# A change to a kernel

A Trainium2 kernel in raw Bass. Each change is traced through the code before it is run; then its result is given, and at the end why.

## The inputs

The reference program's inputs, by name, type and shape:

~~~text
x: float32 [8, 512, 256]
ctx_1024: float32 [8, 512, 256]
L0_xattn_Wq: float32 [256, 256]
L0_xattn_bq: float32 [256]
L0_xattn_Wk: float32 [256, 256]
L0_xattn_bk: float32 [256]
L0_xattn_Wv: float32 [256, 256]
L0_xattn_bv: float32 [256]
L0_xattn_Wo: float32 [256, 256]
L0_xattn_bo: float32 [256]
L0_ffn_W1: float32 [8, 1024, 256]
L0_ffn_b1: float32 [8, 1024]
L0_ffn_W2: float32 [8, 256, 1024]
L0_ffn_b2: float32 [8, 256]
~~~

## The kernel

This version passes the check below. Parts that the changes do not touch are left out, as marked.

~~~python
from contextlib import ExitStack
import concourse.bass as bass
from concourse import mybir
F32 = mybir.dt.float32
F32R = mybir.dt.float32r
ALU = mybir.AluOpType
ACT = mybir.ActivationFunctionType
AX = mybir.AxisListType
P = 128
B = 8
S = 512
D = 256
H = 16
HD = D // H
INTER = 1024
C = S // P
F = D // P
OC = INTER // P
QUADS = H // 4
UNITS = QUADS * 16
LEAD = 28
# ... lines 22 to 25 left out
HALF = 64
KN, KS = HALF - 1, HALF
PAIRS = H // 2
NATS = 3
# ... lines 30 to 46 stand in the diff
LAST_YT_BANKS = (4, 5)
LAST_Z_BANKS = (0, 3, 7, 2)
def xattn_ffn(nc, x, ctxT, wqT, bq, wkT, bk, wvT, bv, woT, bo, w1, b1, w2T, b2, out):
    with ExitStack() as stack:
        def sb(name, shape, dt=F32):
            return stack.enter_context(nc.sbuf_tensor(name, shape, dt))
        def pb(name):
            return stack.enter_context(nc.psum_tensor(name, [P, S], F32))
        def sem(name):
            return stack.enter_context(nc.semaphore(name))
        ident = sb("ident", [P, P])
# ... lines 58 to 62 left out
        w_hi = sb("w_hi", [P, 4, F, D], F32R)
        w_lo = sb("w_lo", [P, 4, F, D], F32R)
# ... lines 65 to 69 left out
        ctx_hi = sb("ctx_hi", [P, F, S], F32R)
        ctx_lo = sb("ctx_lo", [P, F, S], F32R)
        ctx_in = sb("ctx_in", [P, F, S])
        normed = sb("normed", [P, C, D])
        normedT_hi = sb("normedT_hi", [P, F, S], F32R)
        normedT_lo = sb("normedT_lo", [P, F, S], F32R)
# ... lines 76 to 78 left out
        rstd = [sb(f"rstd{i}", [P, C]) for i in range(2)]
        shift = [sb(f"shift{i}", [P, C]) for i in range(2)]
        hi = sb("hi", [P, 2, 2, S], F32R)
        lo = sb("lo", [P, 2, 2, S], F32R)
        qs = sb("qs", [P, PAIRS, S], F32R)
# ... lines 84 to 90 stand in the diff
        even_sum = sb("even_sum", [P, S])
        pair_ctx = sb("pair_ctx", [P, S])
        odd_sum = sb("odd_sum", [P, S])
        sums = sb("sums", [P, 32])
        inv_small = sb("inv_small", [P, 32])
        inv_sum = sb("inv_sum", [P, S])
        attnT_hi = sb("attnT_hi", [P, 2, S], F32R)
        attnT_lo = sb("attnT_lo", [P, 2, S], F32R)
        y = sb("y", [P, C, D])
        w1_in = sb("w1_in", [P, OC, D])
        w2_in = sb("w2_in", [P, OC, D])
        b1_in = sb("b1_in", [P, OC])
# ... lines 103 to 109 stand in the diff
        w_in = probs[0][:, :, :].rearrange("p w (f d) -> p w f d", f=F)
        st_bank = [pb("st0"), pb("st1")]
        nat_bank = [pb(f"nat{i}") for i in range(NATS)]
        pv_bank = pb("pv")
        misc = [pb("misc0"), pb("misc1")]
# ... lines 115 to 119 left out
        ffn_loaded = sem("ffn_loaded")
# ... lines 121 to 130 left out
        act_set = sem("act_set")
        st_done = sem("st_done")
        nat_done = sem("nat_done")
        pv_done = sem("pv_done")
# ... lines 135 to 140 stand in the diff
        yT_done = sem("yT_done")
        z_done = sem("z_done")
        w21_done = sem("w21_done")
        exp_done = sem("exp_done")
        xT_ready = sem("xT_ready")
        yT_ready = sem("yT_ready")
# ... lines 147 to 151 left out
        w21_hi_ready = sem("w21_hi_ready")
        w_hi_ready = sem("w_hi_ready")
        w_ready = sem("w_ready")
        even_out = sem("even_out")
# ... lines 156 to 166 stand in the diff
        y_ready = sem("y_ready")
        out_ready = sem("out_ready")
# ... lines 169 to 172 left out
        norm_ready = [sem("xnorm_ready"), sem("ynorm_ready")]
        v_stacked = sem("v_stacked")
        attn_ready = sem("attn_ready")
        ctx_ready = sem("ctx_ready")
# ... lines 177 to 188 left out
        last_wo = sem("last_wo")
        last_y = sem("last_y")
# ... lines 191 to 199 stand in the diff
            if not post and FIRST_LEAD + 2 * u < u + LEAD:
                return [(b, FIRST_LEAD + 2 * u + i) for i in range(2)]
            n = u + LEAD
# ... lines 203 to 208 stand in the diff
            if not (isinstance(value, int) and value <= 0):
                eng.wait_ge(s, value)
        def wait_apart(eng, s, value):
            wait(eng, s, value)
            if not isinstance(value, int):
                eng.sem_inc(passed[eng.engine], 1)
# ... lines 215 to 223 left out
        def _(sp):
            def load_x(b):
                sp.dma_start(x_in[:, :, :], x[b].rearrange("(p c) d -> p c d", c=C)).then_inc(x_loaded, 16)
# ... lines 227 to 236 left out
            def stack_quad(b, g):
                wait_apart(sp, st_done, UNITS * (b - 1) + 16 * g + 16)
                rows = slice(64 * (g % 2), 64 * (g % 2) + 64)
                for which, dst in ((1, ks), (0, qs)):
                    wait_apart(sp, lo_ready, 4 * b + QK_ORDER.index((which, g // 2)) + 1)
                    for s, halves in enumerate(SLOTS):
                        src = (hi, lo)[halves[which]]
# ... lines 244 to 250 stand in the diff
                             max_hi[:, :].bitcast(F32)).then_inc(max_rows, 16)
            def store_out(b, half):
                wait_apart(sp, out_ready, 2 * b + half + 1)
                sp.dma_start(out[b].rearrange("(p c) d -> p c d", c=C)[:, 2 * half:2 * half + 2, :],
                             y[:, 2 * half:2 * half + 2, :]).then_inc(stored, 16)
            def gather_sums(b, pair):
                n = 2 * b + pair
                wait_apart(sp, even_out, n + 1)
                wait_apart(sp, odd_copied, n + 1)
                wait_apart(sp, recip_ready, n)
                sp.dma_start(sums[0:64, :], even_sum[16:P:32, :]).then_inc(sums_in, 16)
                sp.dma_start(sums[64:P, :], odd_sum[0:P:32, :]).then_inc(sums_in, 16)
# ... lines 263 to 269 left out
            def spread_inverse(b, pair):
                n = 2 * b + pair
                wait_apart(sp, inv_saved, 32 * n + 32)
                wait_apart(sp, attn_ready, n)
                sp.dma_start(inv_sum[:, :],
                             inv_dram.rearrange("j t s -> (j t) s").unsqueeze(1).to_broadcast([8, HD, S]))\
# ... lines 276 to 284 stand in the diff
                    wait_apart(sp, w21_done, 2 * b)
                    wait_apart(sp, b2_part_ready, b)
                    load_ffn(b)
# ... lines 288 to 312 stand in the diff
            load_x(0)
            load_ctx(0)
            load_w(WK, wkT, const_qk)
            sp.dma_start(bqk[:, 1, :], bk).then_inc(const_qk, 16)
            load_w(WQ, wqT, const_qk)
# ... lines 318 to 341 left out
        def _(pe):
            mm = nc.tensor.matmul
            def stay_warm(n, bank):
                for _ in range(n):
                    mm(misc[bank][:, 0:P], ones[:, :], ident[:, :], start=True, stop=True)
            def nat(b, n):
                g, c, (jj, jp) = n // 16, n % 16 // 4, NAT_HEADS[n % 4]
# ... lines 349 to 357 stand in the diff
                if u % 16 == 0:
                    wait(pe, max_rows, 16 * (4 * b + g + 1))
                wait(pe, exp_done, UNITS * b + u - (2 if not prep and u >= LAST_ST + 2 else 1))
                mm(st_of(u, prep)[:, :], ks[rows, 2 * g + jj, kc * P:(kc + 1) * P], qs[rows, 2 * g + jj, :],
                   start=True, stop=True).then_inc(st_done, 1)
            def pv(b, n):
# ... lines 364 to 372 left out
                for j in range(4):
                    last = mm(pv_bank[32 * j:32 * j + 32, :], vs[:, kc, 4 * g + j, :],
                              probs[n % 2][:, j, :], start=(kc == 0), stop=(kc == 3),
                              tile_position=(0, 32 * j), skip_group_check=True)
                last.then_inc(pv_done, 1)
            def product(dst, left, right, start=True, stop=True):
                for n, (i, j) in enumerate(((0, 0), (1, 0), (0, 1))):
                    last = mm(dst, left[i], right[j], start=start and n == 0, stop=stop and n == 2)
                return last
# ... lines 382 to 402 stand in the diff
                last = product(misc[bank][:, :], halves((w_hi, w_lo), ALL, w, f, slice(m * P, (m + 1) * P)),
# ... lines 404 to 412 stand in the diff
                                   halves((w_hi, w_lo), ALL, WV, f, ALL), start=(f == 0), stop=(f == F - 1))
                if c % 2:
                    last.then_inc(v_done, 1)
# ... lines 416 to 535 stand in the diff
                            pv(b - 1, 15)
                    jobs(b, u, post, prep)
# ... lines 538 to 540 left out
            pe.wait_ge(ctx_ready, 1)
# ... lines 542 to 550 left out
            for i in (2, 3):
                for f in range(F):
                    qk(0, i, FIRST_BANKS[i], f)
            pe.wait_ge(w_ready, 3)
            for c in range(C):
                v(0, c, 6 + c // 2)
            pe.wait_ge(lo_ready, 4)
# ... lines 558 to 568 stand in the diff
            pv(LAST, 15)
            pe.wait_ge(last_comb, 1)
            pe.wait_ge(exp_done, UNITS * B)
            for c in range(C):
                last = mm(misc[LAST_SUMS_BANK][:, 8 * c:8 * c + 8], odd_sum[:, c * P:(c + 1) * P],
# ... lines 574 to 588 stand in the diff
            for c in range(C):
                wo_part(misc[LAST_WO_BANKS[c]][:, 0:D], c, 1).then_inc(last_wo, 1)
            pe.wait_ge(b2_part_ready, B)
            pe.wait_ge(w21_ready, B)
# ... lines 593 to 608 left out
        def _(act):
# ... lines 610 to 615 left out
            def xT_copy(b, f, bank):
                wait(act, xT_done, 2 * b + f + 1)
                wait(act, z_done, 2 * (b - 2))
                wait(act, qk_done, 4 * b)
                act.activation(normedT_hi[:, f, :], misc[bank][:, :], ACT.Copy).then_inc(xT_hi, 1)
            def yT_copy(b, f, bank, prep):
                wait(act, yT_done, 2 * b + f + 1)
                wait(act, qk_done, 4 * (b + 2) if prep else 0)
                wait(act, z_done, 2 * b)
                act.activation(normedT_hi[:, f, :], misc[bank][:, :], ACT.Copy).then_inc(yT_hi, 1)
# ... lines 626 to 643 left out
            def odd_quad(b, pair):
                n = 2 * b + pair
                wait(act, pv_done, 16 * b + 8 * pair + 8)
                wait(act, sums_in, 32 * n)
                act.activation(odd_sum[:, :], pv_bank[:, :], ACT.Copy).then_inc(odd_copied, 1)
            def normalise(which, b, src, c0, c1):
                wait(act, rstd_ready[which], b + 1)
                for c in range(c0, c1):
                    act.activation(normed[:, c, :], src[:, c, :], ACT.Identity, bias=shift[which][:, c:c + 1],
                                   scale=rstd[which][:, c:c + 1]).then_inc(norm_ready[which], 1)
            def b2_copy(b):
# ... lines 655 to 670 stand in the diff
                wait(act, qk_done, 4 * b)
                act.activation(ctx_hi[:, :, :], ctx_in[:, :, :], ACT.Copy).then_inc(ctx_hi_ready, 1)
            def attn_split(b, pair):
                n = 2 * b + pair
                wait(act, divided, n + 1)
                wait(act, wo_done, 2 * b)
                act.activation(attnT_hi[:, pair, :], pair_ctx[:, :], ACT.Copy).then_inc(attn_hi_ready, 1)
            def turn(b, post, prep, load):
# ... lines 679 to 685 stand in the diff
                    if prep:
                        if u == 6:
                            wait(act, xT_done, 2 * (b + 1))
# ... lines 689 to 727 stand in the diff
            act.wait_ge(dve_set, 1)
            act.wait_ge(const_qk, CONSTS_QK)
            act.activation(w_hi[:, WK], w_in[:, WK], ACT.Copy).then_inc(w_hi_ready, 1)
            ctx_split(0)
            act.activation(w_hi[:, WQ], w_in[:, WQ], ACT.Copy, scale=SCALE).then_inc(w_hi_ready, 1)
            act.activation(bqk[:, 0, :], bq_in[:, :], ACT.Copy, scale=SCALE).then_inc(act_set, 1)
# ... lines 734 to 737 left out
            xT_copy(0, 1, 3)
            hi_half(0, 1, FIRST_BANKS[1])
            act.wait_ge(const_in, CONSTS)
            act.activation(w_hi[:, WV], w_in[:, WV], ACT.Copy).then_inc(w_hi_ready, 1)
# ... lines 742 to 748 stand in the diff
            ctx_split(1)
            turns(act, turn)
            w21_copy(LAST)
            attn_split(LAST, 1)
            act.wait_ge(yT_done, 2 * LAST)
# ... lines 754 to 757 left out
        def _(dve):
            def row_max(b, n):
                g = n // 16
                wait(dve, nat_done, UNITS * b + n + 1)
# ... lines 762 to 774 stand in the diff
                    dve.bn_stats(stats[which][:, c, :], src[:, c, :]).then_inc(stat_done[which], 1)
            def aggregate(which, b):
                wait(dve, stat_done[which], 4 * b + 4)
                wait_apart(dve, norm_ready[which], 4 * b)
                for c in range(C):
                    dve.bn_aggr(mean_var[which][:, c, :], stats[which][:, c, :]).then_inc(aggr_done[which], 1)
            def lo_half(b, i, bank):
                which, m = QK_ORDER[i]
# ... lines 783 to 786 left out
            def rest(dst, src, hi_part, done):
                dve.tensor_tensor(dst, src, hi_part.bitcast(F32), ALU.subtract).then_inc(done, 1)
            def xT_rest(b, f, bank):
                wait(dve, xT_hi, 2 * b + f + 1)
                wait(dve, qk_done, 4 * b)
                wait(dve, z_done, 2 * (b - 2))
                rest(normedT_lo[:, f, :], misc[bank][:, :], normedT_hi[:, f, :], xT_ready)
            def yT_rest(b, f, bank, prep):
                wait(dve, yT_hi, 2 * b + f + 1)
                wait(dve, qk_done, 4 * (b + 2) if prep else 0)
                wait(dve, z_done, 2 * b)
                rest(normedT_lo[:, f, :], misc[bank][:, :], normedT_hi[:, f, :], yT_ready)
# ... lines 799 to 806 stand in the diff
                                         w_hi[:, w].bitcast(F32), ALU.mult, ALU.subtract).then_inc(w_ready, 1)
            def v_copy(b, half, bank):
                wait(dve, v_done, 2 * b + half + 1)
                wait(dve, v_stacked, 4 * b)
                dve.tensor_tensor(v_nat[:, 2 * half:2 * half + 2, :],
                                  misc[bank][:, :].rearrange("p (c d) -> p c d", c=2), bv_all[:, :, :].to_broadcast([P, 2, D]),
                                  ALU.add).then_inc(v_ready, 1)
            def odd_quad(b, pair):
                n = 2 * b + pair
                wait(dve, odd_copied, n + 1)
                wait(dve, even_masked, n + 1)
                wait(dve, attn_ready, n)
                dve.scalar_tensor_tensor(pair_ctx[:, :], pv_bank[:, :], half_hi[:, 0:1], even_ctx[:, :],
                                         ALU.mult, ALU.add).then_inc(odd_out, 1)
# ... lines 821 to 825 left out
            def y_half(b, half, bank):
# ... lines 827 to 833 left out
            def out_half(b, half, bank):
                wait(dve, z_done, 2 * b + half + 1)
                wait(dve, yb_ready, b + 1)
                dve.tensor_tensor(y[:, 2 * half:2 * half + 2, :],
                                  misc[bank][:, :].rearrange("p (c d) -> p c d", c=2),
# ... lines 839 to 844 stand in the diff
                    if u >= 56 and load:
                        u0, row = 56, b + 2
                    if u0 is not None:
                        if u == u0:
                            wait(dve, x_loaded, 16 * (row + 1))
                        if u in (u0, u0 + 1):
                            c = 2 * (u - u0)
# ... lines 852 to 896 stand in the diff
            dve.tensor_reduce(half_lo[:, :], halves[:, 0], AX.XY, ALU.add).then_inc(dve_set, 1)
            dve.tensor_reduce(half_hi[:, :], halves[:, 1], AX.XY, ALU.add).then_inc(dve_set, 1)
# ... lines 899 to 912 left out
            w_rest(WV)
            lo_half(0, 2, FIRST_BANKS[2])
            w_rest(WO)
            lo_half(0, 3, FIRST_BANKS[3])
# ... lines 917 to 925 stand in the diff
            dve.scalar_tensor_tensor(odd_sum[:, :], pv_bank[:, :], half_lo[:, 0:1], odd_sum[:, :],
                                     ALU.mult, ALU.add).then_inc(last_comb, 1)
            dve.wait_ge(even_masked, 2 * B)
            dve.wait_ge(attn_ready, 2 * LAST + 1)
# ... lines 930 to 967 left out
        def _(pool):
# ... lines 969 to 989 left out
            def divide(b, pair):
                n = 2 * b + pair
                wait(pool, inv_ready, 16 * n + 16)
                wait(pool, odd_out, n + 1)
                pool.tensor_tensor(pair_ctx[:, :], pair_ctx[:, :], inv_sum[:, :], ALU.mult).then_inc(divided, 1)
# ... lines 995 to 1034 left out
            def turn(b, post, prep, load):
                if not post:
                    inverse_root(0, b + 1)
# ... lines 1038 to 1055 stand in the diff
                if load:
                    inverse_root(0, b + 2)
                add_bo(b)
            pool.memset(ident[:, :], 0.0).then_inc(pool_set, 1)
# ... lines 1060 to 1109 left out
~~~

## The check

Each version is built for the chip and then run in the instruction-level simulator with its race detector on. The run must end, and the outputs must be finite and agree with the reference within bounds. A version can fail by a data race, a semaphore race, a deadlock, NaN or inf, wrong values, a read of memory that it has not written, or a refusal by the build. The simulator fills memory that was never written with NaN and refuses most reads of bytes that still belong to an earlier tile.

## Change 1, to the kernel above

~~~diff
--- before.py
+++ after.py
@@ -30,17 +30,26 @@
 LAST = B - 1
 B2_STEPS = 11
 WQ, WK, WV, WO = range(4)
-ATTN_SPLIT = 59
+ATTN_SPLIT = 58
 ST_HEADS = ((0, 0), (0, 1), (1, 0), (1, 1))
 NAT_HEADS = ((0, 1), (0, 0), (1, 1), (1, 0))
 STACKS = 2 * len(SLOTS) * 16
 QK_ORDER = ((1, 0), (1, 1), (0, 0), (0, 1))
-QK_UNITS = (8, 9, 15, 16, 17, 19, 20, 21)
 QK_BANKS = (0, 1, 0, 1)
 FIRST_BANKS = (0, 1, 4, 5)
-W21_UNITS = ((29, 31, 32, 33, 34, 35, 36, 37), (51, 53, 55, 57, 59, 60, 61, 63))
+RING = UNITS + QUADS
+STEPS = ((0, 0), (0, 1), (1, 0), (1, 1))
+K_UNITS = (4, 5, 7, 8)
+XT_UNITS = (12, 13)
+Q_UNITS = (16, 17, 19, 20)
+B2_UNIT = 22
+WO_UNITS = (24, 25, 27, 28)
+V_UNITS = (32, 33, 35, 36)
+YT_UNITS = (39, 40)
 Z_UNITS = (44, 45, 47, 48)
-HALF_UNITS = (10, 17, 20, 22)
+W21_UNITS = ({51: (0, 1), 52: (2, 3), 53: (4, 5), 55: (6, 7)},
+             {56: (0,), 57: (1, 2), 59: (3, 4), 60: (5,), 61: (6,), 63: (7,)})
+HALF_UNITS = (9, 10, 21, 22)
 LAST_ST = 42
 LAST_WO_BANKS = (4, 5, 6, 1)
 LAST_SUMS_BANK, LAST_INV_BANK = 2, 3
@@ -84,7 +93,7 @@
         ks = sb("ks", [P, PAIRS, S], F32R)
         v_nat = sb("v_nat", [P, C, D])
         vs = sb("vs", [P, C, H, 32])
-        neg_max = sb("neg_max", [P, 2, 16])
+        neg_max = sb("neg_max", [P, 2, P])
         max_hi = sb("max_hi", [16, P], F32R)
         probs = [sb(f"probs{i}", [P, 4, S]) for i in range(2)]
         even_ctx = sb("even_ctx", [P, S])
@@ -103,7 +112,6 @@
         b2_in = sb("b2_in", [1, D])
         b2_part = sb("b2_part", [P, 5, D])
         b2_all = sb("b2_all", [P, D])
-        w21_half = sb("w21_half", [P, D])
         w21_hi = sb("w21_hi", [P, F, D], F32R)
         w21_lo = sb("w21_lo", [P, F, D], F32R)
         inv_dram = nc.dram_tensor("inv_dram", (4, 2, S), F32, kind="Internal").ap()
@@ -135,6 +143,7 @@
         maxT_done = sem("maxT_done")
         xT_done = sem("xT_done")
         qk_done = sem("qk_done")
+        half_done = {job: sem(f"{job}_half_done") for job in ("k", "xT", "q", "wo", "v", "yT", "z", "w21")}
         v_done = sem("v_done")
         wo_done = sem("wo_done")
         b2_done = sem("b2_done")
@@ -156,11 +165,9 @@
         even_masked = sem("even_masked")
         odd_copied = sem("odd_copied")
         b2_ready = sem("b2_ready")
-        w21_first = sem("w21_first")
         w21_ready = sem("w21_ready")
         max_done = sem("max_done")
         lo_ready = sem("lo_ready")
-        max_ready = sem("max_ready")
         v_ready = sem("v_ready")
         odd_out = sem("odd_out")
         recip_ready = sem("recip_ready")
@@ -191,9 +198,13 @@
         last_norm = sem("last_norm")
         last_z = sem("last_z")
         passed = {e.engine: sem(f"passed_{n}") for e, n in
-                  ((nc.sync, "sp"), (nc.vector, "dve"), (nc.gpsimd, "pool"))}
-        def nat_of(n):
-            return nat_bank[n % NATS if n < UNITS - 1 else 1]
+                  ((nc.sync, "sp"), (nc.vector, "dve"), (nc.gpsimd, "pool"), (nc.tensor, "pe"))}
+        def at_nat(n):
+            return n + n // 16
+        def at_maxT(g):
+            return 17 * g + 16
+        def ring(at):
+            return nat_bank[at % NATS]
         def st_of(u, prep):
             return (st_bank + nat_bank)[u % 3] if not prep and u >= LAST_ST else st_bank[u % 2]
         def nats_of(b, u, post, prep):
@@ -203,6 +214,11 @@
             if n < UNITS:
                 return [(b, n)]
             return [(b + 1, n - UNITS)] if prep else []
+        def maxT_of(b, u, prep):
+            n = u + LEAD
+            if n % 16 or (n > UNITS and not prep):
+                return None
+            return (b, n // 16 - 1) if n <= UNITS else (b + 1, (n - UNITS) // 16 - 1)
         CONSTS_QK = 4 * 16
         CONSTS = 4 * 16
         def wait(eng, s, value):
@@ -244,7 +260,7 @@
                         sp.dma_start(dst[s:P:4, 2 * g:2 * g + 2, :].bitcast(F32),
                                      src[rows, which, g // 2, :].bitcast(F32)).then_inc(stacked[g], 16)
             def store_max(b, g):
-                wait_apart(sp, max_ready, 4 * b + g + 1)
+                wait_apart(sp, max_done, RING * b + at_maxT(g) + 1)
                 wait_apart(sp, st_done, UNITS * (b - 1) + 16 * g + 16)
                 dst = qs[KN:P:HALF, 2 * g:2 * g + 2, :].bitcast(F32)
                 sp.dma_start(dst.rearrange("a h (c t) -> a (h c) t", c=C),
@@ -276,9 +292,12 @@
                     .then_inc(inv_ready, 16)
             def turn(b, post, prep, load):
                 if post:
+                    stack_quad(b, 3)
                     gather_sums(b - 1, 1)
-                    stack_quad(b, 3)
                 store_max(b, 1)
+                if load:
+                    wait_apart(sp, norm_ready[0], 4 * (b + 2))
+                    load_x(b + 2)
                 if post:
                     save_inverse(b - 1, 1)
                     spread_inverse(b - 1, 1)
@@ -288,25 +307,23 @@
                 if prep:
                     stack_quad(b + 1, 0)
                 store_max(b, 2)
+                if prep:
+                    stack_quad(b + 1, 1)
+                gather_sums(b, 0)
                 if load:
-                    wait_apart(sp, norm_ready[0], 4 * (b + 2))
-                    load_x(b + 2)
                     wait_apart(sp, v_done, 2 * (b + 2))
                     wait_apart(sp, qk_done, 4 * (b + 2))
                     load_ctx(b + 2)
-                if prep:
-                    stack_quad(b + 1, 1)
-                gather_sums(b, 0)
                 store_max(b, 3)
                 save_inverse(b, 0)
+                spread_inverse(b, 0)
+                if prep:
+                    stack_quad(b + 1, 2)
                 if post:
                     store_out(b - 1, 0)
-                spread_inverse(b, 0)
-                if post:
                     store_out(b - 1, 1)
                 load_y(b)
                 if prep:
-                    stack_quad(b + 1, 2)
                     store_max(b + 1, 0)
             def load_w(which, src, done):
                 sp.dma_start(w_in[:, which], src.rearrange("(f p) d -> p f d", p=P)).then_inc(done, 16)
@@ -349,9 +366,16 @@
                 rows = slice(HALF * jp, HALF * jp + KN)
                 if n % 16 == 0:
                     wait(pe, stacked[g], STACKS * (b + 1))
-                wait(pe, max_done, UNITS * b + {0: -3, 1: 0, 2: -1, UNITS - 1: n - 1}.get(n, n - 2))
-                mm(nat_of(n)[:, :], qs[rows, 2 * g + jj, c * P:(c + 1) * P], ks[rows, 2 * g + jj, :],
+                at = at_nat(n)
+                wait(pe, max_done, RING * b + {0: -1, 1: 0, 2: -2}.get(at, at - 2))
+                mm(ring(at)[:, :], qs[rows, 2 * g + jj, c * P:(c + 1) * P], ks[rows, 2 * g + jj, :],
                    start=True, stop=True).then_inc(nat_done, 1)
+            def maxT(b, g, rows):
+                at = at_maxT(g)
+                wait_apart(pe, max_done, RING * b + at)
+                cols = slice(rows.start, rows.stop)
+                return nc.tensor.transpose(ring(at)[:, cols],
+                                           neg_max[rows, g % 2, :], ident[rows, cols])
             def st(b, u, prep):
                 g, kc, (jj, jp) = u // 16, u % 16 // 4, ST_HEADS[u % 4]
                 rows = slice(HALF * jp, HALF * jp + KS)
@@ -382,21 +406,29 @@
             def halves(pair, *index):
                 return [t[index] for t in pair]
             ALL = slice(None)
+            TILES = (slice(0, HALF), slice(HALF, P))
+            TERMS = ((0, 0), (1, 0), (0, 1))
+            def order(phase):
+                return (0, 1) if phase == 0 else (1, 0)
+            def crossed(job, count, phase):
+                if phase == 1:
+                    wait_apart(pe, half_done[job], count)
             def transposeT(bank, f, done):
                 for c in range(C):
                     last = nc.tensor.transpose(misc[bank][:, c * P:(c + 1) * P],
                                                normed[:, c, f * P:(f + 1) * P], ident[:, :])
                 last.then_inc(done, 1)
+            def transposed(phase, job, done):
+                for c in range(C):
+                    for t in order(phase):
+                        f, rows = t ^ phase, TILES[t]
+                        last = nc.tensor.transpose(misc[f][:, c * P + HALF * t:c * P + HALF * t + HALF],
+                                                   normed[rows, c, f * P:(f + 1) * P], ident[rows, rows])
+                        if c == C - 1:
+                            last.then_inc(done if phase else half_done[job], 1)
             def xT(b, f, bank):
                 wait(pe, norm_ready[0], 4 * b + 4)
                 transposeT(bank, f, xT_done)
-            def yT(b, f, bank):
-                wait(pe, norm_ready[1], 4 * b + 4)
-                transposeT(bank, f, yT_done)
-            def maxT(b, g, bank):
-                wait(pe, max_done, UNITS * b + 16 * g + 16)
-                nc.tensor.transpose(misc[bank][0:16, 0:P], neg_max[:, g % 2, :],
-                                    ident[:, :]).then_inc(maxT_done, 1)
             def qk(b, i, bank, f):
                 which, m = QK_ORDER[i]
                 src, w = ((normedT_hi, normedT_lo), WQ) if which == 0 else ((ctx_hi, ctx_lo), WK)
@@ -404,9 +436,31 @@
                                halves(src, ALL, f, ALL), start=(f == 0), stop=(f == F - 1))
                 if f == F - 1:
                     last.then_inc(qk_done, 1)
+            def qk_step(which, phase, f):
+                src, w = ((normedT_hi, normedT_lo), WQ) if which == 0 else ((ctx_hi, ctx_lo), WK)
+                for n, (i, j) in enumerate(TERMS):
+                    for t in order(phase):
+                        m, rows = t ^ phase, TILES[t]
+                        last = mm(misc[m][:, :], (w_hi, w_lo)[i][rows, w, f, m * P:(m + 1) * P], src[j][rows, f, :],
+                                  start=(phase == 0 and f == 0 and n == 0), stop=(phase == 1 and f == F - 1 and n == 2))
+                        if f == F - 1 and n == 2:
+                            last.then_inc(qk_done if phase else half_done["qk"[which]], 1)
+            def rows_step(job, lefts, rights, phase, s, done):
+                for f in range(F):
+                    for n, (i, j) in enumerate(TERMS):
+                        for t in order(phase):
+                            half, rows = t ^ phase, TILES[t]
+                            c = 2 * half + s
+                            last = mm(misc[half][:, s * D:(s + 1) * D], lefts[i][rows, f, c * P:(c + 1) * P],
+                                      rights[j](rows, f), start=(phase == 0 and s == 0 and f == 0 and n == 0),
+                                      stop=(phase == 1 and s == 1 and f == F - 1 and n == 2), skip_group_check=True)
+                            if s == 1 and f == F - 1 and n == 2:
+                                last.then_inc(done if phase else half_done[job], 1)
+            def weight(w):
+                return [lambda rows, f, part=part: part[rows, w, f, :] for part in (w_hi, w_lo)]
+            def merged():
+                return [lambda rows, f, part=part: part[rows, f, :] for part in (w21_hi, w21_lo)]
             def v(b, c, bank):
-                if c == 0:
-                    wait(pe, ctx_ready, b + 1)
                 for f in range(F):
                     last = product(misc[bank][:, (c % 2) * D:(c % 2 + 1) * D],
                                    halves((ctx_hi, ctx_lo), ALL, f, slice(c * P, (c + 1) * P)),
@@ -416,120 +470,104 @@
             def wo_part(dst, c, f):
                 return product(dst, halves((attnT_hi, attnT_lo), ALL, f, slice(c * P, (c + 1) * P)),
                                halves((w_hi, w_lo), ALL, WO, f, ALL), start=(f == 0), stop=(f == F - 1))
-            def wo_(b, c, bank):
-                if c == 0:
-                    wait(pe, attn_ready, 2 * b + 2)
-                for f in range(F):
-                    last = wo_part(misc[bank][:, (c % 2) * D:(c % 2 + 1) * D], c, f)
-                if c % 2:
-                    last.then_inc(wo_done, 1)
             def b2sum(b, bank):
                 wait(pe, b2_part_ready, b + 1)
                 mm(misc[bank][:, 0:D], ones[:, :], b2_part[:, 0, :], start=True, stop=True).then_inc(b2_done, 1)
             def z_part(dst, c, f, start):
                 return product(dst, halves((normedT_hi, normedT_lo), ALL, f, slice(c * P, (c + 1) * P)),
                                halves((w21_hi, w21_lo), ALL, f, ALL), start=start, stop=(f == F - 1))
-            def z(b, c, bank):
-                if c == 0:
-                    wait(pe, yT_ready, 2 * b + 2)
-                    wait(pe, w21_ready, b + 1)
-                for f in range(F):
-                    last = z_part(misc[bank][:, (c % 2) * D:(c % 2 + 1) * D], c, f, f == 0)
-                if c % 2:
-                    last.then_inc(z_done, 1)
-            def w21_part(b, n, bank):
+            def w21_part(n, bank):
                 f, o = n // OC, n % OC
-                if n == 0:
-                    wait(pe, ffn_loaded, 64 * (b + 1))
                 last = mm(misc[bank][:, 0:D], w1_in[:, o, f * P:(f + 1) * P], w2_in[:, o, :],
                           start=(o == 0), stop=(o == OC - 1))
                 if o == OC - 1:
                     last.then_inc(w21_done, 1)
+            def w21_step(phase, o):
+                for t in order(phase):
+                    f, rows = t ^ phase, TILES[t]
+                    last = mm(misc[f][:, 0:D], w1_in[rows, o, f * P:(f + 1) * P], w2_in[rows, o, :],
+                              start=(phase == 0 and o == 0), stop=(phase == 1 and o == OC - 1))
+                    if o == OC - 1:
+                        last.then_inc(w21_done if phase else half_done["w21"], 1)
             def jobs(b, u, post, prep):
-                if prep:
-                    if u == 0:
-                        wait(pe, max_ready, 4 * b + 1)
-                        wait(pe, w21_first, b + (0 if post else 1))
-                    if u in (0, 1):
-                        v(b + 1, u, 1)
-                    if u == 3:
+                if prep and u in K_UNITS:
+                    phase, f = STEPS[K_UNITS.index(u)]
+                    if u == K_UNITS[0]:
+                        wait(pe, w21_ready, b if post else 1)
+                        wait(pe, v_ready, 2 * b + 2)
+                        wait(pe, ctx_ready, b + 2)
+                    if f == 0:
+                        crossed("k", 2 * b + 2, phase)
+                    qk_step(1, phase, f)
+                if prep and u in XT_UNITS:
+                    phase = XT_UNITS.index(u)
+                    if phase == 0:
+                        wait(pe, lo_ready, 4 * b + 6)
+                        wait_apart(pe, norm_ready[0], 4 * b + 8)
+                    crossed("xT", 2 * b + 2, phase)
+                    transposed(phase, "xT", xT_done)
+                if prep and u in Q_UNITS:
+                    phase, f = STEPS[Q_UNITS.index(u)]
+                    if u == Q_UNITS[0]:
+                        wait(pe, xT_ready, 2 * b + 4)
+                    if f == 0:
+                        crossed("q", 2 * b + 2, phase)
+                    qk_step(0, phase, f)
+                if post and u in WO_UNITS:
+                    phase, half = STEPS[WO_UNITS.index(u)]
+                    if u == WO_UNITS[0]:
+                        wait(pe, b2_ready, b)
+                        wait(pe, lo_ready, 4 * b + 8 if prep else 0)
+                        wait(pe, attn_ready, 2 * b)
+                    if half == 0:
+                        crossed("wo", 2 * b, phase)
+                    rows_step("wo", (attnT_hi, attnT_lo), weight(WO), phase, half, wo_done)
+                if prep and u in V_UNITS:
+                    phase, half = STEPS[V_UNITS.index(u)]
+                    if u == V_UNITS[0]:
+                        wait(pe, y_ready, 2 * b if post else 0)
+                        wait(pe, lo_ready, 4 * b + 8)
+                    if half == 0:
+                        crossed("v", 2 * b + 2, phase)
+                    rows_step("v", (ctx_hi, ctx_lo), weight(WV), phase, half, v_done)
+                if post and u in YT_UNITS:
+                    phase = YT_UNITS.index(u)
+                    if phase == 0:
+                        wait(pe, v_ready, 2 * b + 4 if prep else 0)
+                        wait(pe, y_ready, 2 * b)
+                        wait_apart(pe, norm_ready[1], 4 * b)
+                    crossed("yT", 2 * b, phase)
+                    transposed(phase, "yT", yT_done)
+                if post and u in Z_UNITS:
+                    phase, half = STEPS[Z_UNITS.index(u)]
+                    if u == Z_UNITS[0]:
+                        wait(pe, yT_ready, 2 * b)
                         wait(pe, w21_ready, b)
-                    if u in (3, 4):
-                        v(b + 1, u - 1, 0)
-                if u == 7:
-                    wait(pe, max_ready, 4 * b + 1)
-                    wait(pe, v_ready, 2 * b + 3 if prep else 0)
-                    maxT(b, 1, 1)
-                if prep:
-                    if u == 11:
-                        wait(pe, max_ready, 4 * b + 2)
-                        xT(b + 1, 0, 1)
-                    if u == 12:
-                        wait(pe, lo_ready, 4 * b + 5)
-                        xT(b + 1, 1, 0)
-                    if u in QK_UNITS:
-                        i, f = QK_UNITS.index(u) // 2, QK_UNITS.index(u) % 2
-                        if u == QK_UNITS[0]:
-                            wait(pe, v_ready, 2 * b + 4)
-                        if i in (1, 2) and f == 0:
-                            wait(pe, xT_ready, 2 * b + 2 + i)
-                        if i == 3 and f == 0:
-                            wait(pe, lo_ready, 4 * b + 6)
-                        qk(b + 1, i, QK_BANKS[i], f)
-                if u == 23:
-                    wait(pe, lo_ready, 4 * b + 7 if prep else 0)
-                    wait(pe, w21_ready, b)
-                    maxT(b, 2, 0)
-                if post:
-                    if u == 24:
-                        wait(pe, lo_ready, 4 * b + 8 if prep else 0)
-                        wait(pe, max_ready, 4 * b + 2)
-                    if u in (24, 25):
-                        wo_(b - 1, u - 24, 1)
-                    if u == 27:
-                        wait(pe, max_ready, 4 * b + 3)
-                    if u in (27, 28):
-                        wo_(b - 1, u - 25, 0)
-                    if u == 31:
-                        wait(pe, y_ready, 2 * b)
-                        b2sum(b - 1, 0)
-                if post and u in W21_UNITS[0]:
-                    n = W21_UNITS[0].index(u)
-                    if n == 0:
-                        wait(pe, y_ready, 2 * b - 1)
-                    w21_part(b, n, 1)
-                if post:
-                    if u == 36:
-                        wait(pe, b2_ready, b)
-                        yT(b - 1, 0, 0)
-                    if u == 39:
-                        wait(pe, w21_first, b + 1)
-                        yT(b - 1, 1, 1)
-                if u == 40:
-                    wait(pe, yT_ready, 2 * b - 1 if post else 0)
-                    wait(pe, max_ready, 4 * b + 3)
-                    maxT(b, 3, 0)
-                if post and u in Z_UNITS:
-                    c = Z_UNITS.index(u)
-                    if c == 0:
-                        wait(pe, max_ready, 4 * b + 4)
-                    z(b - 1, c, c // 2)
-                if u in W21_UNITS[1]:
-                    n = W21_UNITS[1].index(u)
-                    if n == 0:
-                        wait(pe, out_ready, 2 * b - 1 if post else 0)
-                        wait(pe, max_ready, 4 * b + 4)
-                    w21_part(b, OC + n, 0)
-                if u == 54 and prep:
-                    wait(pe, out_ready, 2 * b if post else 0)
-                    wait(pe, w21_first, b + 1)
-                    maxT(b + 1, 0, 1)
+                    if half == 0:
+                        crossed("z", 2 * b, phase)
+                    rows_step("z", (normedT_hi, normedT_lo), merged(), phase, half, z_done)
+                for phase in range(2):
+                    for o in W21_UNITS[phase].get(u, ()) if post else ():
+                        if phase == 0 and o == 0:
+                            wait(pe, out_ready, 2 * b)
+                            wait(pe, ffn_loaded, 64 * (b + 1))
+                        if o == 0:
+                            crossed("w21", 2 * b, phase)
+                        w21_step(phase, o)
             def turn(b, post, prep, load):
                 for u in range(UNITS):
+                    turned = maxT_of(b, u, prep)
+                    if turned:
+                        maxT(*turned, TILES[1])
                     st(b, u, prep)
                     for row, n in nats_of(b, u, post, prep):
                         nat(row, n)
+                    if turned:
+                        maxT(*turned, TILES[0]).then_inc(maxT_done, 1)
                     if u % 4 == 2:
+                        if post and u == B2_UNIT:
+                            wait(pe, lo_ready, 4 * b + 7 if prep else 0)
+                            b2sum(b - 1, 0)
                         if u > 4:
                             pv(b, u // 4 - 1)
                         elif post:
@@ -558,11 +596,13 @@
             pe.wait_ge(dve_set, 5)
             pe.wait_ge(v_ready, 2)
             for n in range(FIRST_LEAD):
+                if n == 16:
+                    maxT(0, 0, slice(0, P)).then_inc(maxT_done, 1)
                 nat(0, n)
-                if n < OC:
-                    w21_part(0, n, 1)
-                if n == 17:
-                    maxT(0, 0, 0)
+                if n == 0:
+                    pe.wait_ge(ffn_loaded, 64)
+                if n < F * OC:
+                    w21_part(n, n // OC)
             pe.wait_ge(rows_set, 2)
             pe.wait_ge(ones_in, 16)
             turns(pe, turn)
@@ -574,15 +614,17 @@
                           pick[:, :, :].rearrange("p j t -> p (j t)"), start=True, stop=True)
             last.then_inc(last_sums, 1)
             pe.wait_ge(attn_ready, 2 * LAST + 1)
-            pe.wait_ge(max_done, UNITS * B)
+            pe.wait_ge(max_done, RING * B)
             pe.wait_ge(out_ready, 2 * LAST)
-            for c in range(C):
+            for c in range(C - 1):
                 wo_part(misc[LAST_WO_BANKS[c]][:, 0:D], c, 0)
             pe.wait_ge(last_recip, 1)
             for c in range(C):
                 last = mm(misc[LAST_INV_BANK][:, c * P:(c + 1) * P],
                           even_sum[:, c * P:(c + 1) * P], ident[:, :], start=True, stop=True)
             last.then_inc(last_inv, 1)
+            pe.wait_ge(w21_ready, B)
+            wo_part(misc[LAST_WO_BANKS[C - 1]][:, 0:D], C - 1, 0)
             pe.wait_ge(odd_out, 2 * B)
             stay_warm(10, 7)
             pe.wait_ge(last_attn, 1)
@@ -655,16 +697,11 @@
                 wait(act, b2_done, b + 1)
                 wait(act, yb_ready, b)
                 act.activation(b2_all[:, :], misc[0][:, 0:D], ACT.Copy).then_inc(b2_ready, 1)
-            def w21_copy_first(b):
-                wait(act, w21_done, 2 * b + 1)
-                wait(act, w21_ready, b)
-                act.activation(w21_half[:, :], misc[1][:, 0:D], ACT.Copy).then_inc(w21_first, 1)
             def w21_copy(b):
                 wait(act, z_done, 2 * b)
-                wait(act, w21_first, b + 1)
-                act.activation(w21_hi[:, 0, :], w21_half[:, :], ACT.Copy).then_inc(w21_hi_ready, 1)
                 wait(act, w21_done, 2 * b + 2)
-                act.activation(w21_hi[:, 1, :], misc[0][:, 0:D], ACT.Copy).then_inc(w21_hi_ready, 1)
+                for f in range(F):
+                    act.activation(w21_hi[:, f, :], misc[f][:, 0:D], ACT.Copy).then_inc(w21_hi_ready, 1)
             def ctx_split(b):
                 wait(act, ctx_loaded, 16 * (b + 1))
                 wait(act, v_done, 2 * b)
@@ -679,7 +716,7 @@
                 for u in range(UNITS):
                     exp(b, u, prep)
                     if post:
-                        if u == 0:
+                        if u == 0 and not (isinstance(b, int) and b == 1):
                             w21_copy(b - 1)
                         if u == 3:
                             odd_quad(b - 1, 1)
@@ -689,39 +726,34 @@
                             wait(act, yT_done, 2 * (b - 1) if post else 0)
                         if u in (6, 7):
                             normalise(0, b + 1, x_in, 2 * (u - 6), 2 * (u - 6) + 2)
-                        if u in (12, 13):
-                            f = u - 12
-                            xT_copy(b + 1, f, 1 - f)
+                        if u in (14, 15):
+                            xT_copy(b + 1, u - 14, u - 14)
                         if u in HALF_UNITS:
                             i = HALF_UNITS.index(u)
                             hi_half(b + 1, i, QK_BANKS[i])
+                    if post and u == 18:
+                        attn_split(b - 1, 1)
                     if u in (19, 51):
                         even_quad(b, u // 32)
-                    if u in (22, 54):
+                    if post and u == 23:
+                        b2_copy(b - 1)
+                    if u in (24, 54):
                         mask_even(b, u // 32)
                     if not prep and u == 57:
                         wait(act, sums_in, 32 * (2 * b + 1))
                         act.activation(odd_sum[:, :], even_sum[:, :], ACT.Copy,
                                        scale=half_hi[:, 0:1]).then_inc(last_even, 1)
+                    if u == 35:
+                        odd_quad(b, 0)
                     if post:
-                        if u == 32:
-                            b2_copy(b - 1)
-                        if u == 33:
+                        if u == 36:
                             wait(act, xT_done, 2 * (b + 2) if prep else 0)
                             wait(act, yT_done, 2 * (b - 1))
-                        if u in (33, 34):
-                            normalise(1, b - 1, y, 2 * (u - 33), 2 * (u - 33) + 2)
-                        if u == 37:
-                            yT_copy(b - 1, 0, 0, prep)
-                    if u == 35:
-                        odd_quad(b, 0)
-                    if post and u == 38:
-                        w21_copy_first(b)
-                    if post and u == 40:
-                        yT_copy(b - 1, 1, 1, prep)
-                    if post and u == 21:
-                        attn_split(b - 1, 1)
-                    if load and u == 43:
+                        if u in (36, 37):
+                            normalise(1, b - 1, y, 2 * (u - 36), 2 * (u - 36) + 2)
+                        if u in (41, 42):
+                            yT_copy(b - 1, u - 41, u - 41, prep)
+                    if load and u == 50:
                         ctx_split(b + 2)
                     if u == ATTN_SPLIT:
                         attn_split(b, 0)
@@ -742,7 +774,7 @@
             hi_half(0, 2, FIRST_BANKS[2])
             act.activation(w_hi[:, WO], w_in[:, WO], ACT.Copy).then_inc(w_hi_ready, 1)
             hi_half(0, 3, FIRST_BANKS[3])
-            w21_copy_first(0)
+            w21_copy(0)
             act.wait_ge(dve_set, 4)
             act.wait_ge(w_ready, 4)
             act.wait_ge(ctx_loaded, 32)
@@ -762,13 +794,13 @@
                 if n % 16 == 0:
                     wait(dve, maxT_done, 4 * b + g - 1)
                 jj, jp = NAT_HEADS[n % 4]
-                at = 8 * jp + 4 * jj + n % 16 // 4
-                dve.tensor_reduce(neg_max[:, g % 2, at:at + 1], nat_of(n)[:, :], AX.X, ALU.max,
+                col = 8 * jp + 4 * jj + n % 16 // 4
+                dve.tensor_reduce(neg_max[:, g % 2, col:col + 1], ring(at_nat(n))[:, :], AX.X, ALU.max,
                                   negate=True).then_inc(max_done, 1)
-            def max_halves(b, g, bank):
+            def max_row(b, g):
                 wait(dve, maxT_done, 4 * b + g + 1)
                 wait(dve, max_rows, 16 * (4 * b + g))
-                dve.tensor_copy(max_hi[:, :], misc[bank][0:16, 0:P]).then_inc(max_ready, 1)
+                dve.tensor_copy(max_hi[:, :], ring(at_maxT(g))[0:16, 0:P]).then_inc(max_done, 1)
             def statistics(which, b, src, c0, c1):
                 wait(dve, aggr_done[which], 4 * b)
                 for c in range(c0, c1):
@@ -799,8 +831,8 @@
             def w21_rest(b):
                 wait(dve, w21_hi_ready, 2 * b + 2)
                 wait(dve, z_done, 2 * b)
-                dve.tensor_tensor(w21_lo[:, 0, :], w21_half[:, :], w21_hi[:, 0, :].bitcast(F32), ALU.subtract)
-                rest(w21_lo[:, 1, :], misc[0][:, 0:D], w21_hi[:, 1, :], w21_ready)
+                dve.tensor_tensor(w21_lo[:, 0, :], misc[0][:, 0:D], w21_hi[:, 0, :].bitcast(F32), ALU.subtract)
+                rest(w21_lo[:, 1, :], misc[1][:, 0:D], w21_hi[:, 1, :], w21_ready)
             def w_rest(w):
                 wait(dve, w_hi_ready, (WK, WQ, WV, WO).index(w) + 1)
                 dve.scalar_tensor_tensor(w_lo[:, w], w_in[:, w], SCALE if w == WQ else 1.0,
@@ -839,6 +871,9 @@
                                   y[:, 2 * half:2 * half + 2, :], ALU.add).then_inc(out_ready, 1)
             def turn(b, post, prep, load):
                 for u in range(UNITS):
+                    turned = maxT_of(b, u, prep)
+                    if turned:
+                        max_row(*turned)
                     for row, n in nats_of(b, u, post, prep):
                         row_max(row, n)
                     u0, row = (0, b + 1) if not post else (None, None)
@@ -852,45 +887,35 @@
                             statistics(0, row, x_in, c, c + 2)
                         if u == u0 + 2:
                             aggregate(0, row)
+                    if post and u == 1 and not (isinstance(b, int) and b == 1):
+                        w21_rest(b - 1)
                     if post:
                         if u == 3:
                             odd_quad(b - 1, 1)
                         if u == 11:
                             invert(b - 1, 1)
-                    if prep and u in (3, 5):
-                        v_copy(b + 1, (u - 3) // 2, (5 - u) // 2)
-                    if post and u == 1:
-                        w21_rest(b - 1)
-                    if u == 8:
-                        max_halves(b, 1, 1)
-                    if prep and u in (13, 14):
-                        xT_rest(b + 1, u - 13, 14 - u)
-                    if post and u in (38, 41):
-                        f = (u - 38) // 3
-                        yT_rest(b - 1, f, f, prep)
                     if prep and u in HALF_UNITS:
                         i = HALF_UNITS.index(u)
                         lo_half(b + 1, i, QK_BANKS[i])
-                    if u == 24:
-                        max_halves(b, 2, 0)
+                    if prep and u in (14, 15):
+                        xT_rest(b + 1, u - 14, u - 14)
                     if post:
-                        if u in (26, 29):
-                            half = (u - 26) // 3
-                            y_half(b - 1, half, 1 - half)
-                        if u == 30:
+                        if u in (29, 30):
+                            y_half(b - 1, u - 29, u - 29)
+                        if u == 31:
                             aggregate(1, b - 1)
                     if u == 35:
                         odd_quad(b, 0)
-                    if u == 41:
-                        max_halves(b, 3, 0)
-                    if post and u in (46, 49):
-                        half = (u - 46) // 3
-                        out_half(b - 1, half, half)
-                    if u == 44:
+                    if prep and u in (37, 38):
+                        v_copy(b + 1, u - 37, u - 37)
+                    if post and u in (42, 43):
+                        yT_rest(b - 1, u - 42, u - 42, prep)
+                    if u == 45:
                         invert(b, 0)
-                    if u == 55 and prep:
-                        max_halves(b + 1, 0, 1)
+                    if post and u in (49, 50):
+                        out_half(b - 1, u - 49, u - 49)
             dve.memset(ones[:, :], 1.0).then_inc(dve_set, 1)
+            dve.memset(neg_max[:, :, :], 0.0)
             dve.memset(ks[:, :, :].bitcast(F32), 0.0).then_inc(dve_set, 1)
             dve.wait_ge(pool_set, 3)
             halves = ident[:, :].rearrange("p (j h d) -> p h j d", j=4, h=2)
@@ -917,9 +942,10 @@
             v_copy(0, 0, 6)
             v_copy(0, 1, 7)
             for n in range(FIRST_LEAD):
+                if n == 16:
+                    max_row(0, 0)
                 row_max(0, n)
-                if n == 18:
-                    max_halves(0, 0, 0)
+            w21_rest(0)
             turns(dve, turn)
             dve.wait_ge(pv_done, 16 * B)
             dve.wait_ge(last_even, 1)
@@ -1038,18 +1064,16 @@
                 if post:
                     v_stack(b, 3)
                     divide(b - 1, 1)
-                if prep:
-                    v_stack(b + 1, 0)
-                if post:
                     attn_rest(b - 1, 1)
                     inverse_root(1, b - 1)
                     add_b2(b - 1)
                 if prep:
+                    v_stack(b + 1, 0)
                     v_stack(b + 1, 1)
+                b2_parts(b)
+                divide(b, 0)
                 if load:
                     ctx_rest(b + 2)
-                b2_parts(b)
-                divide(b, 0)
                 attn_rest(b, 0)
                 if prep:
                     v_stack(b + 1, 2)
~~~

### Trace

1. Hunks in order.
- Constants: new unit tables, `RING = UNITS + QUADS` = 68, `ATTN_SPLIT` 58.
- `neg_max` grows to `[P, 2, P]`; `w21_half`, `w21_first`, `max_ready` go.
- `half_done` adds 8 semaphores; `passed` gains a PE entry.
- `at_nat`, `at_maxT`, `ring` replace `nat_of`; `maxT_of` is new.
- SP: `store_max` waits on `max_done`; loads and stores are reordered.
- PE: `nat` and `maxT` share the three `nat_bank`s; `transposed`, `qk_step`, `rows_step`, `w21_step` write `misc[0]`/`misc[1]` from row tiles 0:64 and 64:128; `jobs`, prologue and tail are rewritten.
- ACT: `w21_copy` reads both misc banks; units move.
- DVE: `max_row` increments `max_done`; `memset(neg_max)` is added; `w21_rest(0)` enters the prologue.
- Pool: order inside `turn` changes.

2. Ring banks. `at_maxT(g)` = 16, 33, 50, 67, banks 1, 0, 2, 1. `at_nat(16)` = 17, bank 2. DVE issues `max_row` before `row_max` at u = 4, 20, 36, 52, so `max_done` counts 68 per batch in ring order. A normal position waits for `at - 2`, the count that covers position `at - 3`, the same bank.
Batch edge: position 0 (bank 0) last used at 66 needs 68b−1, given as −1. Position 1 (bank 1) last used at 67 needs 68b, given as 0. Position 2 last used at 65 needs 68b−2, given as −2. `maxT` waits for `RING * b + at`, all 16 `row_max` of the quad. The banks are ordered.

3. Does `maxT(..., TILES[1])` share a bank with another row tile at once? It writes `ring(at)[:, 64:128]` from rows 64:128. Then `st` and `nat` run, then `maxT(..., TILES[0])` writes `ring(at)[:, 0:64]` from rows 0:64. At u = 4, `ST_HEADS[0]` = (0,0) gives rows 0:64, and `nat` n = 32 has `NAT_HEADS[0]` = (0,1), rows 64:127. No semaphore lies between the two transposes. The Trainium skill page "TensorE: Matmul & The Clock Gate" states that matmuls start and end in program order, while those in different row groups overlap. The `nat` on rows 64:127 follows the first transpose in the same row group. Whether that keeps the second transpose out of the bank is not shown by any printed wait. This is a possible bank conflict.

4. Second `maxT` wait: it passes at once. `wait_apart` adds `sem_inc(passed[...])` for register values, and PE now has an entry. `neg_max` columns 16:128 are zeroed by the memset, which precedes every `row_max` on DVE. The memset carries no increment. PE reads `neg_max` only after `max_done`, so the bytes are written.

5. Phase crossing. `qk_step` phase 0: t=0 writes bank 0, t=1 writes bank 1. Phase 1: t=1 writes bank 0, t=0 writes bank 1. `half_done` gets 2 per batch. k, xT, q, v run for b = 0.. with prep and wait `2b+2`. wo, yT, z, w21 run from b = 1 and wait `2b`. Each count equals the total after phase 0. The key `"qk"[which]` gives "q" for 0 and "k" for 1. Done order in phase 1 is bank 0, then bank 1, matching `QK_ORDER` and `QK_BANKS`.

6. Accumulation flags in `rows_step`. `start` is set only at phase 0, s = 0, f = 0, n = 0, once per bank. The Trainium skill page "PSUM — Partial Sum Buffer" says that this clears the bits of the whole bank, so the first s = 1 matmul overwrites. Later ones add. Chunk `c = 2*half + s` lands in bank `half`, as the copies expect. The sums are right.

7. Between jobs, bank 0 ends a job on tile 1 and starts the next on tile 0. K→xT waits `lo_ready >= 4b+6`, xT→Q `xT_ready >= 2b+4`, Q→b2sum `4b+7`, WO waits `b2_ready` and `4b+8`. V waits `y_ready 2b`, yT `v_ready 2b+4`, Z `yT_ready 2b`, w21 `out_ready 2b`. K waits `w21_ready >= b`: at b = 2 that is `w21_rest(1)`, run at DVE u = 1. At b = 1 no w21 ran in turn 0, so the prologue count 1 is enough. Every handover has its wait.

8. SP order. `load_ffn(b)` waits `w21_done >= 2b`; the prologue gives 2 and each post turn gives 2. `store_out(b-1)` now follows `stack_quad(b+1, 2)`, which needs `st_done >= 64b+48` and `lo_ready >= 4b+7`; both arrive without SP. `load_x(b+2)` needs `norm_ready[0] >= 4b+8` from ACT u = 7. `gather_sums(b-1,1)` follows `stack_quad(b,3)`, which needs the whole previous turn of `st`. No cycle shows.

9. Readers of `normed`. `normalise(1)` waits `xT_done >= 2(b+2)`, and `normalise(0)` waits `yT_done >= 2(b-1)`. Both semaphores reach these counts only after both f halves are read; covered.

10. Prologue `w21_copy(0)` on ACT. It waits `w21_done >= 2`, which comes from the PE loop after `pe.wait_ge(lo_ready, 4)`, `dve_set >= 5` and `v_ready >= 2`. Does any of these depend on ACT work after `w21_copy(0)`? `lo_ready` comes from `hi_half(0,3)`, which is earlier. The old `w21_copy_first(0)` waited on the same loop at count 1. The loop's `nat(0, n)` up to n = 15 needs DVE `row_max` and `stacked[0]`, none from ACT. The wait is met.

11. Prologue banks. `w21_part(n, n // OC)` now writes `misc[0]` at n = 0, earlier than the old `maxT(0,0,0)` at n = 17; `lo_ready >= 4` frees banks 0 and 1. DVE `w21_rest(0)` follows ACT's reads via `w21_hi_ready >= 2`. `FIRST_LEAD` is left out; the old loop reached n = 18, so 16 is reached.

12. `ctx_split(b+2)` at ACT u = 50 waits `v_done` and `qk_done`. Pool `ctx_rest(b+2)` moves after `divide(b,0)`, and K waits `ctx_ready >= b+2`. `attn_split(b,0)` at u = 58 needs `divide(b,0)`, fed by `invert` at DVE u = 45. `invert`, `y_half`, `ctx_rest` and `turns` are left out.

13. Tail. `w21_rest(LAST)` is in lines left out. `misc[1]` is now written only after `w21_ready >= B`; banks 4, 5, 6 are not misc 0/1. The mapping of indices 2 to 7 is left out.

14. Semaphore counts. `max_done` reaches 544 and all its increments are on DVE in order. `wait(pe, w21_ready, b)` and `half_done` have single producers. Two increments of `half_done` come from one engine in order, and each wait takes the full count.

15. Weighing. Counts, flags and bank handovers close, as far as the printed lines show. The riskiest new access is the pair of half transposes into one ring bank in step 3. At u = 4 they are separated by `st` and by `nat(row, n)` on rows 64:127, with matmuls ordered on PE, but no semaphore lies between them, while every other tile crossing has `crossed`. The page on PSUM warns that different row tiles may not write one bank at once. A bank conflict there is possible; nothing else found is certain. The forecast is a narrow pass, resting on the intervening same-tile `nat` matmul, with a data race the likeliest failure.

Verdict before the run: it passes the check (chance of passing: 52 in 100).

### Result

The version failed with a data race.

~~~text
PsumBankConflict: PSUM bank conflict (core 0): PE WRITE(nat0) and the earlier PE WRITE(nat0) both use PSUM bank 2, partitions 0-31, and nothing orders them: the earlier instruction is PE instruction #134 and engine PE is only synchronized with PE instructions through #133. PSUM collision: two Tensor Engine matmuls from different row tiles (stationary operands at SBUF partitions 64 and 0, tiling mode 64x128) write the same PSUM bank quadrant (partitions 0-127 and 0-127) without ordering. The PE array runs different row tiles of one tiling mode concurrently; on trn2 this is NRT error 1004 (PSUM_COLLISION) at 4 or more fp32 columns per matmul and silently wrong sums at 1-2 columns.
Prior Instruction I-821 :  PE Matmult wait:S[max_done]>=33 out=[dt.float32@nat0_set+64:[[512, 128], [1, 64]]] in=[dt.float32@ident_set+8256:[[128, 64], [1, 64]], dt.float32@neg_max_set+16512:[[256, 64], [1, 128]]] start_tensor_calc=True stop_tensor_calc=True is_transpose=True tile_size=(64, 128) tile_position=(64, 0) 
Current Instruction I-828 :  PE Matmult wait:S[max_done]>=33 out=[dt.float32@nat0_set:[[512, 128], [1, 64]]] in=[dt.float32@ident_set:[[128, 64], [1, 64]], dt.float32@neg_max_set+128:[[256, 64], [1, 128]]] start_tensor_calc=True stop_tensor_calc=True is_transpose=True tile_size=(64, 128) tile_position=(0, 0)  update:S[maxT_done]++1
~~~

## Trying a fix

Step 3 found this: in the message I-821 writes `nat0` from partitions 64 and I-828 from partition 0. Both wait for `max_done` 33, which covers PE only through #133, not #134. The first half needs its own increment, awaited before the second half.

~~~diff
--- before.py
+++ after.py
@@ -144,5 +144,5 @@
         xT_done = sem("xT_done")
         qk_done = sem("qk_done")
-        half_done = {job: sem(f"{job}_half_done") for job in ("k", "xT", "q", "wo", "v", "yT", "z", "w21")}
+        half_done = {job: sem(f"{job}_half_done") for job in ("k", "xT", "q", "wo", "v", "yT", "z", "w21", "maxT")}
         v_done = sem("v_done")
         wo_done = sem("wo_done")
@@ -559,9 +559,10 @@
                     turned = maxT_of(b, u, prep)
                     if turned:
-                        maxT(*turned, TILES[1])
+                        maxT(*turned, TILES[1]).then_inc(half_done["maxT"], 1)
                     st(b, u, prep)
                     for row, n in nats_of(b, u, post, prep):
                         nat(row, n)
                     if turned:
+                        wait_apart(pe, half_done["maxT"], 4 * turned[0] + turned[1])
                         maxT(*turned, TILES[0]).then_inc(maxT_done, 1)
                     if u % 4 == 2:
~~~

The second half now starts only after the first half has completed. The prologue transpose is whole and adds nothing, so quad g of batch b is increment `4 * b + g`: 1, 2, 3, then 4 for the next batch. Each later increment follows the wait on PE, so no cycle arises. One more semaphore is used. The remaining risk is a later race or deadlock in the rewritten schedule, which this early stop hid. Chance of passing: 77 in 100.

The patched version passed the check.

Within the check, no second fault was hidden behind this one; the patched version was not run on a chip. The reason given above for the absence of a cycle was the wrong one: no cycle arises because each awaited increment stands ahead of its wait in PE's order. The increments of this semaphore come from one engine in order, and each wait takes the full count, which keeps it free of a race. The added increment and wait cure the fault: the second half starts only after the first has completed. The patch keeps the split and gives up the overlap of the two halves. One 128-row transpose, as in the prologue, would need no wait between halves but would undo the split.

## Why change 1 failed

The rule stands in the message and in the Trainium skill page "PSUM — Partial Sum Buffer": different row tiles of one tiling mode must not write the same PSUM bank quadrant at once, and software must synchronise them; here the disjoint columns do not help. Before the change each `maxT` was a single transpose over all 128 rows, so it had no second row tile to order.

On a chip an overlap gives error 1004. Whether the intervening `st` and `nat` prevent the overlap was not run.

The trace in hindsight. Step 3 found the exact pair, noted "No semaphore lies between the two transposes", and stopped at "a possible bank conflict". Step 15 then forecast "a narrow pass, resting on the intervening same-tile `nat` matmul". It assumed that program order plus one matmul in rows 64:127 orders the two writes. Step 3 had itself said that no printed wait shows this, and the PSUM page that step 15 cites leaves that ordering to software. The code showed it too: every other tile swap inside a job passes through `crossed`, and the handovers between jobs have the waits of step 7 (so step 15's "every other tile crossing has `crossed`" was too wide), while the two `maxT` calls share one wait value. The check asks for an ordering wait, so the missing one was certain on every schedule.

Step 2's "The banks are ordered" holds from one ring position to the next use of its bank; it does not cover the two writes inside one `maxT` position. Step 8 miscounts: `stack_quad(b+1, 2)` needs `lo_ready` at 4b+6 and 4b+8, not 4b+7. Its "both arrive without SP" is also loose, since `st` waits on `max_rows`, which SP's `store_max(b, 2)` raises; that call comes earlier in SP's order, so the conclusion that no cycle shows stands. The trace named no second fault.

To carry over. When a change splits a matmul or transpose into row tiles of one tiling mode that write one PSUM bank in the same 32-partition quadrant, find, before the second tile issues, an explicit drain on PE or a PE wait for an increment that implies that the first tile's last write to the bank has completed. The increment may come from that instruction, from a later matmul on PE, since matmuls complete in program order, or from an engine that has itself waited for one of these. A wait that was already met before the first tile issued is not that wait, and neither are other matmuls in between that nothing waits for.
